# A change to a kernel

A Trainium2 kernel in raw Bass. Each change is traced through the code before it is run; then its result is given, and at the end why.

## The inputs

From the reference program:

~~~python
kernel_name = 'mk_xattn_ffn_d1_seqx_r8_6b2e9e'
~~~

The reference program's inputs, by name, type and shape:

~~~text
x: float32 [32, 128, 128]
ctx_1024: float32 [32, 128, 128]
L0_xattn_Wq: float32 [128, 128]
L0_xattn_bq: float32 [128]
L0_xattn_Wk: float32 [128, 128]
L0_xattn_bk: float32 [128]
L0_xattn_Wv: float32 [128, 128]
L0_xattn_bv: float32 [128]
L0_xattn_Wo: float32 [128, 128]
L0_xattn_bo: float32 [128]
L0_ffn_wqkv: float32 [2, 128, 1536]
L0_ffn_q_scale: float32 [2, 64]
L0_ffn_k_scale: float32 [2, 64]
L0_ffn_wo: float32 [2, 512, 128]
L0_ffn_ln_g: float32 [2, 128]
L0_ffn_ln_b: float32 [2, 128]
L0_ffn_w1: float32 [2, 128, 682]
L0_ffn_b1: float32 [2, 682]
L0_ffn_w2: float32 [2, 341, 128]
L0_ffn_b2: float32 [2, 128]
~~~

## The kernel

This version passes the check below. Parts that the changes do not touch are left out, as marked.

~~~python
from contextlib import ExitStack
import concourse.bass as bass
from concourse import mybir
fp32 = mybir.dt.float32
bf16 = mybir.dt.bfloat16
ALU = mybir.AluOpType
ACT = mybir.ActivationFunctionType
AX = mybir.AxisListType
LEAD = 4
class Signal:
    def __init__(self, sem, per):
        self.sem, self.per = sem, per
def after(signal, g, k=None):
    return (g + LEAD) * signal.per + (signal.per if k is None else k)
def pipeline(eng, step, count, lags):
    head = lags + lags % 2
    for t in range(head):
        step(t, t % 2, lambda lag, t=t: lag <= t)
    with eng.Fori(head // 2, count // 2) as pair:
        step(2 * pair, 0, lambda lag: True)
        step(2 * pair + 1, 1, lambda lag: True)
    for t in range(count, count + lags):
        step(t, t % 2, lambda lag, t=t: t - lag < count)
def build(nc, ins, out):
    x, ctx_in = ins["x"], ins["ctx_1024"]
    NS, T, D = x.shape
    HX, DX = 16, 8
    HL, DL = 8, 64
    LAYERS = ins["L0_ffn_wqkv"].shape[0]
    INNER = HL * DL
    HID = ins["L0_ffn_w2"].shape[1]
    NJ = (HID + 127) // 128
    REST = HID - 128 * (NJ - 1)
    CH = 4
    EPS = 1e-5
    SCALE_X = float(DX) ** -0.5
    SCALE_L = 8.0
    NG, GW, SLOTS = HX // 2, 2 * DX, 6
    KG = SLOTS * GW
    HIGH, MID, LOW = (slice(0, 3), slice(2, 5)), (slice(3, 6, 2), slice(0, 6, 5)), (4, 1)
    X_STAT, X_PROJ, X_ROT, X_SCORE, X_WEIGH, X_OUT, X_Y = range(7)
    L_PROJ, L_ROT, L_SCORE, L_WEIGH = range(4)
    F_STAT, F_NORM, F_UP, F_DOWN = range(4)
    with ExitStack() as ctx:
        def sb(name, shape, dt=fp32):
            return ctx.enter_context(nc.sbuf_tensor(name, shape, dt))
        def signal(name, per=1):
            return Signal(ctx.enter_context(nc.semaphore(name)), per)
# ... lines 49 to 63 left out
        wx = sb("wx", [128, 4, D])
# ... lines 65 to 82 left out
        hT = sb("hT", [128, 2, 2, 128])
# ... lines 84 to 104 left out
        probT = sb("probT", [128, HX, 128])
        rsum = sb("rsum", [128, HL])
        rsx = sb("rsx", [128, 128])
        o_sb = sb("o_sb", [128, INNER])
        oT = sb("oT", [128, INNER])
        yb = sb("yb", [128, 2, D])
        gate = sb("gate", [128, 2, NJ, 128])
        hid = sb("hid", [128, 2, NJ, 128])
        ps = ctx.enter_context(nc.psum_tensor("ps", [128, 8, 512], fp32))
        S = lambda n: ctx.enter_context(nc.semaphore(n))
# ... lines 115 to 120 left out
        x_tr, x_trc, x_proj, x_vproj = (signal(n) for n in ("x_tr", "x_trc", "x_proj", "x_vproj"))
        x_bias, x_v = signal("x_bias"), signal("x_v", 2)
        x_t, x_rot, x_bo = signal("x_t", 3), signal("x_rot"), signal("x_bo")
        x_hi, x_rest, x_mid, x_lo = signal("x_hi", 2), signal("x_rest"), signal("x_mid", 2), signal("x_lo", 2)
        x_qkt, x_qkc = signal("x_qkt", 4), signal("x_qkc", 4)
        x_s, x_max = signal("x_s", HX // CH), signal("x_max", HX // CH)
        x_topp, x_topt, x_toptc = signal("x_topp", 4), signal("x_topt"), signal("x_toptc")
        x_st, x_exp, x_pv = (signal(n, HX // CH) for n in ("x_st", "x_exp", "x_pv"))
        x_rsum, x_o, x_wo, x_res = signal("x_rsum", 2), signal("x_o", 2), signal("x_wo"), signal("x_res")
        x_stat2, x_mv2, x_ve2, x_rstd2 = (signal(n) for n in ("x_stat2", "x_mv2", "x_ve2", "x_rstd2"))
        y_in = signal("y_in")
        l_yb, l_ht, l_htc = signal("l_yb"), signal("l_ht"), signal("l_htc", 2)
        l_qk, l_vp = signal("l_qk"), signal("l_vp")
        l_raw, l_sq, l_v, l_ss, l_ssc, l_rn = (signal(n) for n in ("l_raw", "l_sq", "l_v", "l_ss", "l_ssc", "l_rn"))
        l_t2, l_t1, l_add, l_rot = signal("l_t2", 2), signal("l_t1"), signal("l_add"), signal("l_rot")
        l_qkt, l_qktc = signal("l_qkt"), signal("l_qktc")
        l_s, l_max, l_sub, l_exp, l_pt, l_ptc, l_pv, l_rsum, l_o = (
            signal(n, HL // CH) for n in ("l_s", "l_max", "l_sub", "l_exp", "l_pt", "l_ptc", "l_pv", "l_rsum", "l_o"))
        l_ot, l_otc, l_wo = signal("l_ot"), signal("l_otc"), signal("l_wo")
# ... lines 140 to 142 left out
        f_gate, f_hid, f_w2 = signal("f_gate", NJ), signal("f_hid", NJ), signal("f_w2")
        def begin(eng, *signals):
            for s in signals:
                eng.sem_inc(s.sem, LEAD * s.per)
        def rows(j):
            return 128 if j < NJ - 1 else REST
        def bc(ap, shape):
            return ap.to_broadcast(shape)
        def settle(eng):
            eng.sem_inc(settled, 1)
# ... lines 153 to 156 left out
        N_CONST = len(consts) + 4
        N_WL, N_WF_IN = 2 + 6, 4 + 2 * NJ + 2
        N_SETUP = 10
        @block.sync
        def _(eng):
# ... lines 162 to 169 left out
            def load(t, p):
                eng.dma_start(x_all[:, bass.ds(t, 1), :], x[bass.ds(t, 1), :, :].rearrange("s t d -> t s d"))\
                   .then_inc(x_in[p], 16)
                eng.dma_start(ctxb[:, p:p + 1, :], ctx_in[bass.ds(t, 1), :, :].rearrange("s t d -> t s d"))\
                   .then_inc(ctx_in_sem[p], 16)
# ... lines 175 to 186 left out
            with eng.Fori(0, LAYERS) as layer:
                def of(name):
                    return ins["L0_ffn_" + name][bass.ds(layer, 1)]
# ... lines 190 to 220 left out
                for half in range(2):
                    for j in range(NJ):
                        lo = half * HID + 128 * j
                        eng.dma_start(b1[0:rows(j), half, j:j + 1],
                                      b1row[lo:lo + rows(j)].rearrange("(n a) -> n a", a=1)).then_inc(wf_in, 16)
                for i, name in enumerate(("ln_g", "ln_b")):
                    eng.dma_start(lgb[:, i:i + 1], of(name).rearrange("a d -> d a")).then_inc(wf_in, 16)
            OUT_CHUNKS = 4
# ... lines 229 to 235 left out
        def _(eng):
# ... lines 237 to 245 left out
            def step_x(t, p, active):
                def project_in():
                    g, b = t - X_PROJ, (p - X_PROJ) % 2
                    eng.wait_ge(x_norm.sem, after(x_norm, g))
                    eng.wait_ge(ctx_in_sem[b], 8 * (g - b + 2))
                    eng.wait_ge(x_trc.sem, after(x_trc, g - 1))
                    eng.wait_ge(x_v.sem, after(x_v, g - 2))
                    eng.wait_ge(x_bias.sem, after(x_bias, g - 1))
                    eng.transpose(ps[:, 1, 0:128], xn[:, b, :], ident[:, :])
                    eng.transpose(ps[:, 1, 128:256], ctxb[:, b, :], ident[:, :]).then_inc(x_tr.sem, 1)
                def project_qk():
                    g, b = t - X_PROJ, (p - X_PROJ) % 2
                    eng.wait_ge(x_trc.sem, after(x_trc, g))
                    eng.matmul(ps[:, 1, 256:384], hT[:, b, 0, :], wx[:, 0, :], start=True, stop=True)
                    eng.matmul(ps[:, 1, 384:512], hT[:, b, 1, :], wx[:, 1, :], start=True, stop=True)\
                       .then_inc(x_proj.sem, 1)
                def project_v():
                    g, b = t - X_ROT, (p - X_ROT) % 2
                    eng.wait_ge(x_v.sem, after(x_v, g - 1))
                    eng.wait_ge(x_bias.sem, after(x_bias, g))
                    if active(X_PROJ):
                        eng.wait_ge(x_trc.sem, after(x_trc, g + 1))
                    eng.matmul(ps[:, 1, 0:128], hT[:, b, 1, :], wx[:, 2, :], start=True, stop=True)\
                       .then_inc(x_vproj.sem, 1)
                def parts_T(i):
                    g, b = t - X_SCORE, (p - X_SCORE) % 2
                    eng.wait_ge(x_lo.sem, after(x_lo, g))
                    eng.wait_ge(x_qkc.sem, after(x_qkc, g - 1, i + 3))
                    for n in range(4):
                        mm = eng.matmul(ps[0:KG, 2 + i % 2, n * 128:(n + 1) * 128],
                                        parts[:, b, i // 2, (i % 2) * 4 + n, :, :].rearrange("p s d -> p (s d)"),
                                        identb[:, :], start=True, stop=True)
                    mm.then_inc(x_qkt.sem, 1)
                def scores(c):
                    g, b = t - X_SCORE, (p - X_SCORE) % 2
                    eng.wait_ge(x_qkc.sem, after(x_qkc, g, 3 + c // 2))
                    eng.wait_ge(x_max.sem, after(x_max, g - 1, c + 3))
                    for n in range(2):
                        mm = eng.matmul(ps[:, 4 + c % 2, n * 256:(n + 1) * 256], qx[:, b, 2 * c + n, :],
                                        kx[:, b, 2 * c + n, :, :].rearrange("p a b -> p (a b)"), start=True, stop=True)
                    mm.then_inc(x_s.sem, 1)
                def maxima_T():
                    g = t - X_WEIGH
                    eng.wait_ge(x_topp.sem, after(x_topp, g))
                    eng.wait_ge(x_exp.sem, after(x_exp, g - 1))
                    eng.matmul(ps[0:3 * HX, 0, 0:128], topp[:, :, :].rearrange("p s h -> p (s h)"), identb[:, :],
                               start=True, stop=True).then_inc(x_topt.sem, 1)
                def scores_T(c):
                    g, b = t - X_WEIGH, (p - X_WEIGH) % 2
                    if c == 0:
                        eng.wait_ge(x_toptc.sem, after(x_toptc, g))
                    if c < HX // CH:
                        eng.wait_ge(x_exp.sem, after(x_exp, g - 1, c + 3))
                    if c > 0:
                        eng.wait_ge(x_exp.sem, after(x_exp, g, c))
                    if c == 1:
                        eng.wait_ge(x_v.sem, after(x_v, g))
                        eng.wait_ge(x_res.sem, after(x_res, g - 1))
                    for i in range(CH):
                        h, hv = c * CH + i, (c - 1) * CH + i
                        if c < HX // CH:
                            dst = ps[:, 6 * (1 - c % 2), i * 128:(i + 1) * 128]
                            eng.matmul(dst, sel[:, h, :], topT[:, :], start=True, stop=False)
                            st = eng.matmul(dst, kx[:, b, h // 2, h % 2, :], qx[:, b, h // 2, :],
                                            start=False, stop=True)
                            if i == CH - 1:
                                st.then_inc(x_st.sem, 1)
                        if c > 0:
                            s, n = hv // (HX // 2), hv % (HX // 2)
                            pv = eng.matmul(ps[:, 7, s * 128:(s + 1) * 128],
                                            vx[:, b, s, n * 128:(n + 1) * 128], probT[:, hv, :],
                                            start=(n == 0), stop=(n == HX // 2 - 1))
                            if i == CH - 1:
                                pv.then_inc(x_pv.sem, 1)
                def project_out():
                    g = t - X_OUT
                    eng.wait_ge(x_o.sem, after(x_o, g))
                    eng.matmul(ps[:, 7, 384:512], oT[:, 0:128], wx[:, 3, :], start=True, stop=True)\
                       .then_inc(x_wo.sem, 1)
                if active(X_SCORE):
                    parts_T(0)
                    parts_T(1)
                if active(X_WEIGH):
                    maxima_T()
                if active(X_SCORE):
                    parts_T(2)
                if active(X_WEIGH):
                    scores_T(0)
                if active(X_SCORE):
                    parts_T(3)
                if active(X_PROJ):
                    project_in()
                if active(X_OUT):
                    project_out()
                if active(X_WEIGH):
                    scores_T(1)
                if active(X_SCORE):
                    scores(0)
                if active(X_ROT):
                    project_v()
                if active(X_PROJ):
                    project_qk()
                if active(X_WEIGH):
                    scores_T(2)
                if active(X_SCORE):
                    scores(1)
                if active(X_WEIGH):
                    scores_T(3)
                if active(X_SCORE):
                    scores(2)
                    scores(3)
                if active(X_WEIGH):
                    scores_T(4)
            pipeline(eng, step_x, NS, X_Y)
            with eng.Fori(0, LAYERS) as layer:
                base = layer * NS
                def step_l(t, p, active):
                    def tokens_T():
                        g, b = base + t - L_PROJ, (p - L_PROJ) % 2
                        eng.wait_ge(l_yb.sem, after(l_yb, g))
                        eng.wait_ge(l_htc.sem, after(l_htc, g - 1))
                        eng.transpose(ps[:, 0, 0:128], yb[:, b, :], ident[:, :]).then_inc(l_ht.sem, 1)
                    def project_qk():
                        g, b = base + t - L_PROJ, (p - L_PROJ) % 2
                        eng.wait_ge(l_htc.sem, after(l_htc, g))
                        eng.wait_ge(l_sq.sem, after(l_sq, g - 1))
                        for c in range(2):
                            mm = eng.matmul(ps[:, 1 + c, :], hT[:, b, 0, :], wqkv[:, c * INNER:(c + 1) * INNER],
                                            start=True, stop=True)
                        mm.then_inc(l_qk.sem, 1)
                    def project_v():
                        g, b = base + t - L_ROT, (p - L_ROT) % 2
                        eng.wait_ge(l_htc.sem, after(l_htc, g))
                        eng.wait_ge(l_v.sem, after(l_v, g - 1))
                        eng.matmul(ps[:, 3, :], hT[:, b, 0, :], wqkv[:, 2 * INNER:3 * INNER],
                                   start=True, stop=True).then_inc(l_vp.sem, 1)
                    def qk_T():
                        g, b = base + t - L_SCORE, (p - L_SCORE) % 2
# ... lines 384 to 389 left out
                    def scores():
                        g, b = base + t - L_SCORE, (p - L_SCORE) % 2
                        eng.wait_ge(l_qktc.sem, after(l_qktc, g))
                        for c in range(2):
                            eng.matmul(ps[:, 4 + c, :], identb[:, :], bandm[:, :], start=True, stop=True)
                        for h in range(HL):
                            r, c, s = DL * (h % 2), h % 2, h // 2
                            q = qkT[r:r + DL, b, s * 128:(s + 1) * 128]
                            k = qkT[r:r + DL, b, INNER + s * 128:INNER + (s + 1) * 128]
                            mm = eng.matmul(ps[:, 4 + c, s * 128:(s + 1) * 128], q, k,
                                            start=False, stop=True, skip_group_check=True)
                            if s == CH - 1:
                                mm.then_inc(l_s.sem, 1)
# ... lines 403 to 429 left out
                    def project_out():
                        g = base + t - L_WEIGH
                        eng.wait_ge(l_otc.sem, after(l_otc, g))
                        NB = INNER // 128
                        for i in range(NB):
                            mm = eng.matmul(ps[:, 7, 0:128], oT[:, i * 128:(i + 1) * 128], wol[:, i, :],
                                            start=(i == 0), stop=(i == NB - 1))
                        mm.then_inc(l_wo.sem, 1)
# ... lines 438 to 461 left out
                    def shift():
                        g, b = base + t - F_STAT, (p - F_STAT) % 2
                        eng.wait_ge(f_yb.sem, after(f_yb, g))
                        eng.wait_ge(f_norm.sem, after(f_norm, g - 2))
                        eng.matmul(ps[:, 5 * b, 0:D // 2], shiftm[:, :], yb[:, b, D // 2:D], start=True, stop=True)\
                           .then_inc(f_sh.sem, 1)
                    def tokens_T():
                        g, b = base + t - F_NORM, (p - F_NORM) % 2
                        eng.wait_ge(f_norm.sem, after(f_norm, g))
                        eng.wait_ge(f_tc.sem, after(f_tc, g - 1))
                        eng.transpose(ps[:, 1, 0:128], xn[:, b, :], ident[:, :]).then_inc(f_t.sem, 1)
# ... lines 473 to 500 left out
                pipeline(eng, step_f, NS, F_DOWN)
        @block.scalar
        def _(eng):
            begin(eng, x_trc, x_hi, x_qkc, x_toptc, x_exp, l_htc, l_raw, l_sq, l_v, l_qktc, l_exp, l_ptc, l_otc,
                  f_tc, f_gate)
            eng.wait_ge(setup_t, 1)
            eng.activation(wx[:, :, :].rearrange("p a b -> p (a b)"), ps[:, 0, :], ACT.Copy).then_inc(setup_e, 1)
            def step_x(t, p, active):
                def tokens_T():
                    g, b = t - X_PROJ, (p - X_PROJ) % 2
                    eng.wait_ge(x_tr.sem, after(x_tr, g))
                    eng.wait_ge(x_proj.sem, after(x_proj, g - 2))
                    eng.wait_ge(x_vproj.sem, after(x_vproj, g - 2))
                    eng.activation(hT[:, b, :, :].rearrange("p a b -> p (a b)"), ps[:, 1, 0:256], ACT.Copy)\
                       .then_inc(x_trc.sem, 1)
                def high_parts(i):
                    g, b = t - X_ROT, (p - X_ROT) % 2
                    eng.wait_ge(x_rot.sem, after(x_rot, g))
                    eng.wait_ge(x_qkt.sem, after(x_qkt, g - 2))
                    eng.activation(parts[:, b, i, :, HIGH[i], :],
                                   bc(rot[:, b, i * D:(i + 1) * D].rearrange("p (g d) -> p g d", d=GW).unsqueeze(2),
                                      [128, NG, 3, GW]), ACT.Copy).then_inc(x_hi.sem, 1)
                def parts_T(i):
                    g, b = t - X_SCORE, (p - X_SCORE) % 2
                    eng.wait_ge(x_qkt.sem, after(x_qkt, g, i + 1))
                    eng.wait_ge(x_st.sem, after(x_st, g - 2))
                    n = 4 * (i % 2)
                    src = ps[0:KG, 2 + i % 2, :].rearrange("p (g t) -> p g t", t=128)
                    if i < 2:
                        eng.activation(qx[:, b, n:n + 4, :], src, ACT.Copy).then_inc(x_qkc.sem, 1)
                    else:
                        eng.activation(kx[:, b, n:n + 4, 0, :], src, ACT.Copy, scale=gmask[0:KG, 0:1])
                        eng.activation(kx[:, b, n:n + 4, 1, :], src, ACT.Copy, scale=gmask[0:KG, 1:2])\
                           .then_inc(x_qkc.sem, 1)
                def maxima_T():
                    g = t - X_WEIGH
                    eng.wait_ge(x_topt.sem, after(x_topt, g))
                    eng.wait_ge(x_st.sem, after(x_st, g - 1))
                    eng.activation(topT[:, :], ps[0:3 * HX, 0, 0:128], ACT.Copy).then_inc(x_toptc.sem, 1)
                def exps(c):
                    g = t - X_WEIGH
                    eng.wait_ge(x_st.sem, after(x_st, g, c + 1))
                    eng.wait_ge(x_pv.sem, after(x_pv, g - 1, c + 1))
                    eng.activation(probT[:, c * CH:(c + 1) * CH, :].rearrange("p a b -> p (a b)"),
                                   ps[:, 6 * (1 - c % 2), :], ACT.Exp, scale=SCALE_X).then_inc(x_exp.sem, 1)
                if active(X_SCORE):
                    parts_T(0)
                    parts_T(1)
                if active(X_WEIGH):
                    maxima_T()
                if active(X_SCORE):
                    parts_T(2)
                if active(X_WEIGH):
                    exps(0)
                if active(X_SCORE):
                    parts_T(3)
                if active(X_PROJ):
                    tokens_T()
                if active(X_WEIGH):
                    exps(1)
                if active(X_ROT):
# ... lines 562 to 567 left out
            with eng.Fori(0, LAYERS) as layer:
                base = layer * NS
                def step_l(t, p, active):
                    def tokens_T():
                        g, b = base + t - L_PROJ, (p - L_PROJ) % 2
                        eng.wait_ge(l_ht.sem, after(l_ht, g))
                        eng.wait_ge(l_vp.sem, after(l_vp, g - 2))
                        H = D // 2
                        eng.activation(hT[0:H, b, 0, :], ps[0:H, 0, 0:128], ACT.Copy).then_inc(l_htc.sem, 1)
                        eng.activation(hT[H:D, b, 0, 1:128], ps[H:D, 0, 0:127], ACT.Copy).then_inc(l_htc.sem, 1)
                    def prob_T(c):
                        g = base + t - L_WEIGH
                        eng.wait_ge(l_pt.sem, after(l_pt, g, c + 1))
                        eng.wait_ge(l_pv.sem, after(l_pv, g - 1, c + 1))
                        eng.activation(probT[:, c * CH:(c + 1) * CH, :].rearrange("p a b -> p (a b)"),
                                       ps[:, 6 + c, :], ACT.Copy).then_inc(l_ptc.sem, 1)
                    def raw_qk():
                        g, b = base + t - L_PROJ, (p - L_PROJ) % 2
                        eng.wait_ge(l_qk.sem, after(l_qk, g))
                        eng.wait_ge(l_t1.sem, after(l_t1, g - 2))
                        eng.wait_ge(l_t2.sem, after(l_t2, g - 2))
                        eng.activation(raw[:, b, :, :].rearrange("p a b -> p (a b)"),
                                       ps[:, 1:3, :].rearrange("p a b -> p (a b)"), ACT.Copy).then_inc(l_raw.sem, 1)
                    def square_qk():
                        g = base + t - L_PROJ
                        eng.wait_ge(l_ss.sem, after(l_ss, g - 1))
                        eng.activation(sq[:, :], ps[:, 1:3, :].rearrange("p a b -> p (a b)"), ACT.Square)\
                           .then_inc(l_sq.sem, 1)
                    def value():
                        g, b = base + t - L_ROT, (p - L_ROT) % 2
                        eng.wait_ge(l_vp.sem, after(l_vp, g))
                        eng.wait_ge(l_pv.sem, after(l_pv, g - 2))
                        eng.activation(vl[:, b, :, 0:DL], ps[:, 3, :].rearrange("p (h d) -> p h d", d=DL), ACT.Copy)\
                           .then_inc(l_v.sem, 1)
                    def qk_T():
                        g, b = base + t - L_SCORE, (p - L_SCORE) % 2
                        eng.wait_ge(l_qkt.sem, after(l_qkt, g))
                        eng.wait_ge(l_s.sem, after(l_s, g - 2))
                        eng.activation(qkT[:, b, :], ps[:, 4:6, :].rearrange("p a b -> p (a b)"), ACT.Copy)\
                           .then_inc(l_qktc.sem, 1)
                    def exps(c):
                        g, b = base + t - L_SCORE, (p - L_SCORE) % 2
                        eng.wait_ge(l_sub.sem, after(l_sub, g, c + 1))
                        s = prob[:, b, c * CH:(c + 1) * CH, :].rearrange("p a b -> p (a b)")
                        eng.activation(s, s, ACT.Exp, scale=SCALE_L).then_inc(l_exp.sem, 1)
                    def o_T():
                        g = base + t - L_WEIGH
                        eng.wait_ge(l_ot.sem, after(l_ot, g))
                        eng.wait_ge(l_wo.sem, after(l_wo, g - 1))
                        eng.activation(oT[:, :], ps[:, 6, :], ACT.Copy).then_inc(l_otc.sem, 1)
# ... lines 618 to 638 left out
                    def tokens_T():
                        g, b = base + t - F_NORM, (p - F_NORM) % 2
                        eng.wait_ge(f_t.sem, after(f_t, g))
                        eng.wait_ge(f_w1.sem, after(f_w1, g - 2))
                        eng.activation(hT[:, b, 0, :], ps[:, 1, 0:128], ACT.Identity, scale=lgb[:, 0:1],
                                       bias=lgb[:, 1:2]).then_inc(f_tc.sem, 1)
# ... lines 645 to 658 left out
        def _(eng):
# ... lines 660 to 671 left out
            eng.tensor_copy(identb[:, :], ident[:, :]).then_inc(setup_v, 1)
            eng.tensor_copy(sel[:, :, :], bc(selin[:, :].unsqueeze(2), [3 * HX, HX, 128])).then_inc(setup_v, 1)
            eng.tensor_copy(bandm[:, :].rearrange("p (a b) -> p a b", a=CH),
                            bc(sq[:, 0:128].unsqueeze(1), [128, CH, 128])).then_inc(setup_v, 1)
            eng.wait_ge(setup_v, N_SETUP)
            def step_x(t, p, active):
                def stats(k):
                    g, b = t - X_STAT, (p - X_STAT) % 2
                    if k == 0:
                        eng.wait_ge(x_in[b], 8 * (g - b + 2))
                        settle(eng)
                        eng.bn_stats(st[:, b, 0, :], x_all[:, bass.ds(t, 1), :]).then_inc(x_stat.sem, 1)
                    if k == 1:
                        eng.wait_ge(x_stat.sem, after(x_stat, g))
                        settle(eng)
                        eng.bn_aggr(mv[:, b, :], st[:, b, 0, :]).then_inc(x_mv.sem, 1)
                    if k == 2:
                        eng.wait_ge(x_mv.sem, after(x_mv, g))
                        eng.wait_ge(x_rstd.sem, after(x_rstd, g - 2))
                        eng.tensor_scalar(ve[:, b, :], mv[:, b, 1:2], EPS, None, ALU.add).then_inc(x_ve.sem, 1)
                def normalise():
                    g, b = t - X_PROJ, (p - X_PROJ) % 2
                    eng.wait_ge(x_rstd.sem, after(x_rstd, g))
                    eng.wait_ge(x_tr.sem, after(x_tr, g - 2))
                    eng.tensor_scalar(xn[:, b, :].unsqueeze(1), x_all[:, bass.ds(g, 1), :], mv[:, b, 0:1],
                                      rstd[:, b, :], ALU.subtract, ALU.mult).then_inc(x_norm.sem, 1)
                def bias_qk():
                    g = t - X_PROJ
                    eng.wait_ge(x_proj.sem, after(x_proj, g))
                    eng.wait_ge(x_t.sem, after(x_t, g - 1))
                    eng.tensor_tensor(raw[:, 0, 0, 0:256], ps[:, 1, 256:512], biasx[:, 0:256], ALU.add)\
                       .then_inc(x_bias.sem, 1)
                def bias_v():
                    g, b = t - X_ROT, (p - X_ROT) % 2
                    eng.wait_ge(x_vproj.sem, after(x_vproj, g))
                    eng.wait_ge(x_pv.sem, after(x_pv, g - 2))
                    for s in range(2):
                        lo = 64 * s
                        eng.tensor_tensor(vdiag[:, b, s, :, lo:lo + DX],
                                          ps[:, 1, lo:lo + 64].rearrange("p (h d) -> p h d", d=DX),
                                          biasx[:, 256 + lo:320 + lo].rearrange("p (h d) -> p h d", d=DX), ALU.add)\
                           .then_inc(x_v.sem, 1)
                def rotate():
                    g, b = t - X_ROT, (p - X_ROT) % 2
                    eng.wait_ge(x_t.sem, after(x_t, g))
                    eng.wait_ge(x_rest.sem, after(x_rest, g - 2))
                    eng.tensor_tensor(rot[:, b, 0:256], t1[:, b, 0, 0:256], t2[:, b, 0, 0:256], ALU.add)\
                       .then_inc(x_rot.sem, 1)
                def remainder():
                    g, b = t - X_ROT, (p - X_ROT) % 2
                    eng.wait_ge(x_hi.sem, after(x_hi, g))
                    eng.wait_ge(x_lo.sem, after(x_lo, g - 1))
                    eng.tensor_tensor(rest[:, :].rearrange("p (a g d) -> p a g d", a=2, d=GW),
                                      rot[:, b, 0:256].rearrange("p (a g d) -> p a g d", a=2, d=GW),
                                      parts[:, b, :, :, 2, :], ALU.subtract).then_inc(x_rest.sem, 1)
                def middle_parts(i):
                    g, b = t - X_ROT, (p - X_ROT) % 2
                    eng.wait_ge(x_rest.sem, after(x_rest, g))
                    eng.tensor_copy(parts[:, b, i, :, MID[i], :],
                                    bc(rest[:, i * D:(i + 1) * D].rearrange("p (g d) -> p g d", d=GW).unsqueeze(2),
                                       [128, NG, 2, GW])).then_inc(x_mid.sem, 1)
                def low_parts(i):
                    g, b = t - X_ROT, (p - X_ROT) % 2
                    eng.wait_ge(x_mid.sem, after(x_mid, g, i + 1))
                    eng.tensor_tensor(parts[:, b, i, :, LOW[i], :],
                                      rest[:, i * D:(i + 1) * D].rearrange("p (g d) -> p g d", d=GW),
                                      parts[:, b, i, :, 5, :], ALU.subtract).then_inc(x_lo.sem, 1)
                def maxima(c):
                    g, b = t - X_SCORE, (p - X_SCORE) % 2
                    eng.wait_ge(x_s.sem, after(x_s, g, c + 1))
                    if c == 0:
                        eng.wait_ge(x_topp.sem, after(x_topp, g - 2))
                    eng.tensor_reduce(top[:, b, c * CH:(c + 1) * CH],
                                      ps[:, 4 + c % 2, :].rearrange("p (h k) -> p h k", k=128), AX.X, ALU.max)\
                       .then_inc(x_max.sem, 1)
                def inv_sums(s):
                    g = t - X_OUT
                    eng.wait_ge(x_pv.sem, after(x_pv, g))
                    eng.wait_ge(x_o.sem, after(x_o, g - 1))
                    eng.reciprocal(rsx[64 * s:64 * (s + 1), :], ps[64 * (1 - s):64 * (2 - s), 7, s * 128:(s + 1) * 128])\
                       .then_inc(x_rsum.sem, 1)
                def o_norm(s):
                    g = t - X_OUT
                    eng.wait_ge(x_rsum.sem, after(x_rsum, g, s + 1))
                    eng.wait_ge(x_wo.sem, after(x_wo, g - 1))
                    rows_s = slice(64 * s, 64 * (s + 1))
                    eng.tensor_tensor(oT[rows_s, 0:128], ps[rows_s, 7, s * 128:(s + 1) * 128], rsx[rows_s, :],
                                      ALU.mult).then_inc(x_o.sem, 1)
                def residual():
                    g = t - X_OUT
                    eng.wait_ge(x_wo.sem, after(x_wo, g))
                    eng.wait_ge(x_bo.sem, after(x_bo, g))
                    xi = x_all[:, bass.ds(g, 1), :]
                    eng.tensor_tensor(xi, ps[:, 7, 384:512].unsqueeze(1), xi, ALU.add).then_inc(x_res.sem, 1)
                def stats2(k):
                    g, b = t - X_Y, (p - X_Y) % 2
                    if k == 0:
                        eng.wait_ge(x_res.sem, after(x_res, g))
                        settle(eng)
                        eng.bn_stats(st2[:, b, :], x_all[:, bass.ds(g, 1), :]).then_inc(x_stat2.sem, 1)
                    if k == 1:
                        eng.wait_ge(x_stat2.sem, after(x_stat2, g))
                        settle(eng)
                        eng.bn_aggr(mv2[:, b, :], st2[:, b, :]).then_inc(x_mv2.sem, 1)
                    if k == 2:
                        eng.wait_ge(x_mv2.sem, after(x_mv2, g))
                        eng.wait_ge(x_rstd2.sem, after(x_rstd2, g - 2))
                        eng.tensor_scalar(ve2[:, b, :], mv2[:, b, 1:2], EPS, None, ALU.add).then_inc(x_ve2.sem, 1)
                def normalise_y():
                    g, b = t - X_Y, (p - X_Y) % 2
                    eng.wait_ge(x_rstd2.sem, after(x_rstd2, g))
                    eng.tensor_scalar(y_all[:, bass.ds(g, 1), :], x_all[:, bass.ds(g, 1), :],
                                      mv2[:, b, 0:1], rstd2[:, b, :], ALU.subtract, ALU.mult).then_inc(y_in.sem, 1)
                if active(X_PROJ):
                    normalise()
                if active(X_OUT):
                    inv_sums(0)
                    inv_sums(1)
                    o_norm(0)
                    o_norm(1)
                if active(X_ROT):
                    rotate()
                if active(X_STAT):
                    stats(0)
                if active(X_Y):
                    stats2(0)
                if active(X_OUT):
                    residual()
                if active(X_STAT):
                    stats(1)
                if active(X_Y):
                    stats2(1)
                if active(X_ROT):
                    remainder()
                if active(X_STAT):
                    stats(2)
                if active(X_Y):
                    stats2(2)
                if active(X_ROT):
                    middle_parts(0)
                    middle_parts(1)
                if active(X_SCORE):
                    maxima(0)
                if active(X_ROT):
                    low_parts(0)
                    low_parts(1)
                if active(X_PROJ):
                    bias_qk()
                if active(X_SCORE):
                    maxima(1)
                if active(X_Y):
                    normalise_y()
                if active(X_SCORE):
                    maxima(2)
                    maxima(3)
                if active(X_ROT):
                    bias_v()
            pipeline(eng, step_x, NS, X_Y)
            with eng.Fori(0, LAYERS) as layer:
                base = layer * NS
                eng.memset(hT[:, :, 0, 0:1], 0.0).then_inc(shift_zero, 1)
                eng.wait_ge(wl_in, (layer + 1) * (16 * N_WL))
                eng.wait_ge(l_t2.sem, after(l_t2, base - 1))
                for i in range(4):
                    eng.tensor_tensor(tab[:, i, :], ropel[:, i, :], scales[:, i, :], ALU.mult).then_inc(tab_ready, 1)
                eng.wait_ge(tab_ready, (layer + 1) * 4)
                def step_l(t, p, active):
                    flat = t1[:, 0, :, :].rearrange("p a b -> p (a b)")
                    def cosines():
                        g, b = base + t - L_ROT, (p - L_ROT) % 2
                        eng.wait_ge(l_raw.sem, after(l_raw, g))
                        eng.wait_ge(l_rot.sem, after(l_rot, g - 1))
                        eng.tensor_tensor(t1[:, 0, :, :].rearrange("p a (h d) -> p a h d", d=DL),
# ... lines 845 to 847 left out
                    def squares():
                        g, b = base + t - L_ROT, (p - L_ROT) % 2
                        eng.wait_ge(l_sq.sem, after(l_sq, g))
                        eng.wait_ge(l_ssc.sem, after(l_ssc, g - 2))
                        eng.tensor_reduce(ss[:, b, :], sq[:, :].rearrange("p (h d) -> p h d", d=DL), AX.X, ALU.add)\
                           .then_inc(l_ss.sem, 1)
                    def add_sines():
                        g, b = base + t - L_ROT, (p - L_ROT) % 2
                        eng.wait_ge(l_t1.sem, after(l_t1, g))
                        eng.wait_ge(l_t2.sem, after(l_t2, g))
                        eng.tensor_tensor(flat, flat, t2[:, b, :, :].rearrange("p a b -> p (a b)"), ALU.add)\
                           .then_inc(l_add.sem, 1)
# ... lines 860 to 868 left out
                    def maxima(c):
                        g, b = base + t - L_SCORE, (p - L_SCORE) % 2
                        eng.wait_ge(l_s.sem, after(l_s, g, c + 1))
                        eng.tensor_reduce(top[:, b, c * CH:(c + 1) * CH],
                                          ps[:, 4 + c, :].rearrange("p (h k) -> p h k", k=128), AX.X, ALU.max)\
                           .then_inc(l_max.sem, 1)
# ... lines 875 to 882 left out
                    def inv_sums(c):
                        g = base + t - L_WEIGH
                        o = ps[:, 6 + c, 0:CH * (DL + 1)].rearrange("p (h d) -> p h d", d=DL + 1)
                        eng.wait_ge(l_pv.sem, after(l_pv, g, c + 1))
                        eng.reciprocal(rsum[:, c * CH:(c + 1) * CH].unsqueeze(2), o[:, :, DL:DL + 1])\
                           .then_inc(l_rsum.sem, 1)
                    def o_norm(c):
                        g = base + t - L_WEIGH
                        o = ps[:, 6 + c, 0:CH * (DL + 1)].rearrange("p (h d) -> p h d", d=DL + 1)
                        eng.wait_ge(l_rsum.sem, after(l_rsum, g, c + 1))
                        eng.wait_ge(l_ot.sem, after(l_ot, g - 1))
                        eng.tensor_tensor(o_sb[:, :].rearrange("p (s c d) -> p c s d", c=2, d=DL)[:, c, :, :],
                                          o[:, :, 0:DL],
                                          bc(rsum[:, c * CH:(c + 1) * CH].unsqueeze(2), [128, CH, DL]),
                                          ALU.mult).then_inc(l_o.sem, 1)
                    def residual():
                        g = base + t - L_WEIGH
                        yi = y_all[:, bass.ds(t - L_WEIGH, 1), :]
                        eng.wait_ge(l_wo.sem, after(l_wo, g))
                        eng.wait_ge(l_yb.sem, after(l_yb, g))
                        eng.tensor_tensor(yi, ps[:, 7, 0:128].unsqueeze(1), yi, ALU.add).then_inc(y_attn.sem, 1)
# ... lines 904 to 922 left out
                def step_f(t, p, active):
                    H = D // 2
                    def stats(k):
                        g, b = base + t - F_STAT, (p - F_STAT) % 2
                        if k == 0:
                            eng.wait_ge(f_sh.sem, after(f_sh, g))
                            settle(eng)
                            eng.bn_stats(st[:, b, 0, :], yb[:, b, 0:H])
                            eng.bn_stats(st[:, b, 1, :], ps[:, 5 * b, 0:H]).then_inc(f_stat.sem, 1)
                        if k == 1:
                            eng.wait_ge(f_stat.sem, after(f_stat, g))
                            settle(eng)
                            eng.bn_aggr(mv[:, b, :], st[:, b, :, :].rearrange("p a b -> p (a b)"))\
                               .then_inc(f_mv.sem, 1)
                        if k == 2:
                            eng.wait_ge(f_mv.sem, after(f_mv, g))
                            eng.wait_ge(f_rstd.sem, after(f_rstd, g - 2))
                            eng.tensor_scalar(ve[:, b, :], mv[:, b, 1:2], EPS, None, ALU.add).then_inc(f_ve.sem, 1)
                    def normalise():
                        g, b = base + t - F_NORM, (p - F_NORM) % 2
                        eng.wait_ge(f_rstd.sem, after(f_rstd, g))
                        eng.wait_ge(f_t.sem, after(f_t, g - 2))
                        eng.tensor_scalar(xn[:, b, 0:H], yb[:, b, 0:H], mv[:, b, 0:1], rstd[:, b, :],
                                          ALU.subtract, ALU.mult).then_inc(f_norm.sem, 1)
                        eng.tensor_scalar(xn[:, b, H:D], ps[:, 5 * b, 0:H], mv[:, b, 0:1], rstd[:, b, :],
                                          ALU.subtract, ALU.mult).then_inc(f_norm.sem, 1)
# ... lines 949 to 958 left out
                    def residual():
                        g = base + t - F_DOWN
                        yi = y_all[:, bass.ds(t - F_DOWN, 1), :]
                        eng.wait_ge(f_w2.sem, after(f_w2, g))
                        eng.wait_ge(f_yb.sem, after(f_yb, g))
                        eng.tensor_tensor(yi, ps[:, 4, 0:128].unsqueeze(1), yi, ALU.add).then_inc(y_in.sem, 1)
# ... lines 965 to 990 left out
                def inv_std():
                    g, b = t - X_STAT, (p - X_STAT) % 2
                    eng.wait_ge(x_ve.sem, after(x_ve, g))
                    eng.wait_ge(x_norm.sem, after(x_norm, g - 2))
                    eng.tensor_tensor(rstd[:, b, :], ve[:, b, :], nhalf[:, 0:1], ALU.pow).then_inc(x_rstd.sem, 1)
# ... lines 996 to 1021 left out
                def add_bo():
                    g = t - X_ROT
                    xi = x_all[:, bass.ds(g, 1), :]
                    eng.wait_ge(x_norm.sem, after(x_norm, g))
                    eng.tensor_tensor(xi, xi, box[:, :].unsqueeze(1), ALU.add).then_inc(x_bo.sem, 1)
                def inv_std2():
                    g, b = t - X_Y, (p - X_Y) % 2
                    eng.wait_ge(x_ve2.sem, after(x_ve2, g))
                    eng.wait_ge(y_in.sem, after(y_in, g - 2))
                    eng.tensor_tensor(rstd2[:, b, :], ve2[:, b, :], nhalf[:, 0:1], ALU.pow).then_inc(x_rstd2.sem, 1)
# ... lines 1032 to 1085 left out
                    def inv_std():
                        g, b = base + t - F_STAT, (p - F_STAT) % 2
                        eng.wait_ge(f_ve.sem, after(f_ve, g))
                        eng.wait_ge(f_norm.sem, after(f_norm, g - 2))
                        eng.tensor_tensor(rstd[:, b, :], ve[:, b, :], nhalf[:, 0:1], ALU.pow).then_inc(f_rstd.sem, 1)
# ... lines 1091 to 1094 left out
_INS = ["x", "ctx_1024", "L0_xattn_Wq", "L0_xattn_bq", "L0_xattn_Wk", "L0_xattn_bk", "L0_xattn_Wv", "L0_xattn_bv",
# ... lines 1096 to 1125 left out
def kernel(**inputs):
# ... lines 1127 to 1132 left out
    ins = {name: nc.dram_tensor(name + "_dram", a.shape, mybir.dt.from_np(a.dtype), kind="ExternalInput").ap()
           for name, a in arrays.items()}
    out = nc.dram_tensor("out_dram", inputs["x"].shape, fp32, kind="ExternalOutput").ap()
# ... lines 1136 to 1139 left out
~~~

## The check

Each version is built for the chip and then run in the instruction-level simulator with its race detector on. The run must end, and the outputs must be finite and agree with the reference within bounds. A version can fail by a data race, a semaphore race, a deadlock, NaN or inf, wrong values, a read of memory that it has not written, or a refusal by the build. The simulator fills memory that was never written with NaN and refuses most reads of bytes that still belong to an earlier tile.

## Change 1, to the kernel above

~~~diff
--- before.py
+++ after.py
@@ -105,6 +105,7 @@
         probT = sb("probT", [128, HX, 128])
         rsum = sb("rsum", [128, HL])
         rsx = sb("rsx", [128, 128])
+        ox = sb("ox", [128, 2, 128])
         o_sb = sb("o_sb", [128, INNER])
         oT = sb("oT", [128, INNER])
         yb = sb("yb", [128, 2, D])
@@ -126,7 +127,7 @@
         x_s, x_max = signal("x_s", HX // CH), signal("x_max", HX // CH)
         x_topp, x_topt, x_toptc = signal("x_topp", 4), signal("x_topt"), signal("x_toptc")
         x_st, x_exp, x_pv = (signal(n, HX // CH) for n in ("x_st", "x_exp", "x_pv"))
-        x_rsum, x_o, x_wo, x_res = signal("x_rsum", 2), signal("x_o", 2), signal("x_wo"), signal("x_res")
+        x_pvc, x_rsum, x_o, x_wo, x_res = signal("x_pvc", 4), signal("x_rsum"), signal("x_o"), signal("x_wo"), signal("x_res")
         x_stat2, x_mv2, x_ve2, x_rstd2 = (signal(n) for n in ("x_stat2", "x_mv2", "x_ve2", "x_rstd2"))
         y_in = signal("y_in")
         l_yb, l_ht, l_htc = signal("l_yb"), signal("l_ht"), signal("l_htc", 2)
@@ -251,6 +252,8 @@
                     eng.wait_ge(x_trc.sem, after(x_trc, g - 1))
                     eng.wait_ge(x_v.sem, after(x_v, g - 2))
                     eng.wait_ge(x_bias.sem, after(x_bias, g - 1))
+                    if active(X_Y):
+                        eng.wait_ge(x_res.sem, after(x_res, g - 5))
                     eng.transpose(ps[:, 1, 0:128], xn[:, b, :], ident[:, :])
                     eng.transpose(ps[:, 1, 128:256], ctxb[:, b, :], ident[:, :]).then_inc(x_tr.sem, 1)
                 def project_qk():
@@ -300,7 +303,7 @@
                         eng.wait_ge(x_exp.sem, after(x_exp, g, c))
                     if c == 1:
                         eng.wait_ge(x_v.sem, after(x_v, g))
-                        eng.wait_ge(x_res.sem, after(x_res, g - 1))
+                        eng.wait_ge(x_pvc.sem, after(x_pvc, g - 1))
                     for i in range(CH):
                         h, hv = c * CH + i, (c - 1) * CH + i
                         if c < HX // CH:
@@ -320,11 +323,18 @@
                 def project_out():
                     g = t - X_OUT
                     eng.wait_ge(x_o.sem, after(x_o, g))
-                    eng.matmul(ps[:, 7, 384:512], oT[:, 0:128], wx[:, 3, :], start=True, stop=True)\
+                    eng.wait_ge(x_res.sem, after(x_res, g - 1))
+                    if active(X_ROT):
+                        eng.wait_ge(x_v.sem, after(x_v, g + 2))
+                    if active(X_PROJ):
+                        eng.wait_ge(x_trc.sem, after(x_trc, g + 4))
+                    eng.matmul(ps[:, 1, 128:256], oT[:, 0:128], wx[:, 3, :], start=True, stop=True)\
                        .then_inc(x_wo.sem, 1)
                 if active(X_SCORE):
                     parts_T(0)
                     parts_T(1)
+                if active(X_PROJ):
+                    project_in()
                 if active(X_WEIGH):
                     maxima_T()
                 if active(X_SCORE):
@@ -333,28 +343,25 @@
                     scores_T(0)
                 if active(X_SCORE):
                     parts_T(3)
-                if active(X_PROJ):
-                    project_in()
+                    scores(0)
+                if active(X_WEIGH):
+                    scores_T(1)
+                if active(X_SCORE):
+                    scores(1)
                 if active(X_OUT):
                     project_out()
-                if active(X_WEIGH):
-                    scores_T(1)
-                if active(X_SCORE):
-                    scores(0)
                 if active(X_ROT):
                     project_v()
                 if active(X_PROJ):
                     project_qk()
+                if active(X_SCORE):
+                    scores(2)
                 if active(X_WEIGH):
                     scores_T(2)
                 if active(X_SCORE):
-                    scores(1)
+                    scores(3)
                 if active(X_WEIGH):
                     scores_T(3)
-                if active(X_SCORE):
-                    scores(2)
-                    scores(3)
-                if active(X_WEIGH):
                     scores_T(4)
             pipeline(eng, step_x, NS, X_Y)
             with eng.Fori(0, LAYERS) as layer:
@@ -501,7 +508,7 @@
                 pipeline(eng, step_f, NS, F_DOWN)
         @block.scalar
         def _(eng):
-            begin(eng, x_trc, x_hi, x_qkc, x_toptc, x_exp, l_htc, l_raw, l_sq, l_v, l_qktc, l_exp, l_ptc, l_otc,
+            begin(eng, x_trc, x_hi, x_qkc, x_toptc, x_exp, x_pvc, l_htc, l_raw, l_sq, l_v, l_qktc, l_exp, l_ptc, l_otc,
                   f_tc, f_gate)
             eng.wait_ge(setup_t, 1)
             eng.activation(wx[:, :, :].rearrange("p a b -> p (a b)"), ps[:, 0, :], ACT.Copy).then_inc(setup_e, 1)
@@ -543,19 +550,30 @@
                     eng.wait_ge(x_pv.sem, after(x_pv, g - 1, c + 1))
                     eng.activation(probT[:, c * CH:(c + 1) * CH, :].rearrange("p a b -> p (a b)"),
                                    ps[:, 6 * (1 - c % 2), :], ACT.Exp, scale=SCALE_X).then_inc(x_exp.sem, 1)
+                def outputs():
+                    g = t - X_OUT
+                    eng.wait_ge(x_pv.sem, after(x_pv, g))
+                    eng.wait_ge(x_o.sem, after(x_o, g - 1))
+                    for s in range(2):
+                        own, other = slice(64 * s, 64 * (s + 1)), slice(64 * (1 - s), 64 * (2 - s))
+                        for i, part in enumerate((own, other)):
+                            eng.activation(ox[own, i, :], ps[part, 7, s * 128:(s + 1) * 128], ACT.Copy)\
+                               .then_inc(x_pvc.sem, 1)
                 if active(X_SCORE):
                     parts_T(0)
                     parts_T(1)
+                if active(X_OUT):
+                    outputs()
                 if active(X_WEIGH):
                     maxima_T()
                 if active(X_SCORE):
                     parts_T(2)
+                if active(X_PROJ):
+                    tokens_T()
                 if active(X_WEIGH):
                     exps(0)
                 if active(X_SCORE):
                     parts_T(3)
-                if active(X_PROJ):
-                    tokens_T()
                 if active(X_WEIGH):
                     exps(1)
                 if active(X_ROT):
@@ -744,25 +762,22 @@
                     eng.tensor_reduce(top[:, b, c * CH:(c + 1) * CH],
                                       ps[:, 4 + c % 2, :].rearrange("p (h k) -> p h k", k=128), AX.X, ALU.max)\
                        .then_inc(x_max.sem, 1)
-                def inv_sums(s):
+                def inv_sums():
                     g = t - X_OUT
-                    eng.wait_ge(x_pv.sem, after(x_pv, g))
+                    eng.wait_ge(x_pvc.sem, after(x_pvc, g))
                     eng.wait_ge(x_o.sem, after(x_o, g - 1))
-                    eng.reciprocal(rsx[64 * s:64 * (s + 1), :], ps[64 * (1 - s):64 * (2 - s), 7, s * 128:(s + 1) * 128])\
-                       .then_inc(x_rsum.sem, 1)
-                def o_norm(s):
+                    eng.reciprocal(rsx[:, :], ox[:, 1, :]).then_inc(x_rsum.sem, 1)
+                def o_norm():
                     g = t - X_OUT
-                    eng.wait_ge(x_rsum.sem, after(x_rsum, g, s + 1))
+                    eng.wait_ge(x_rsum.sem, after(x_rsum, g))
                     eng.wait_ge(x_wo.sem, after(x_wo, g - 1))
-                    rows_s = slice(64 * s, 64 * (s + 1))
-                    eng.tensor_tensor(oT[rows_s, 0:128], ps[rows_s, 7, s * 128:(s + 1) * 128], rsx[rows_s, :],
-                                      ALU.mult).then_inc(x_o.sem, 1)
+                    eng.tensor_tensor(oT[:, 0:128], ox[:, 0, :], rsx[:, :], ALU.mult).then_inc(x_o.sem, 1)
                 def residual():
                     g = t - X_OUT
                     eng.wait_ge(x_wo.sem, after(x_wo, g))
                     eng.wait_ge(x_bo.sem, after(x_bo, g))
                     xi = x_all[:, bass.ds(g, 1), :]
-                    eng.tensor_tensor(xi, ps[:, 7, 384:512].unsqueeze(1), xi, ALU.add).then_inc(x_res.sem, 1)
+                    eng.tensor_tensor(xi, ps[:, 1, 128:256].unsqueeze(1), xi, ALU.add).then_inc(x_res.sem, 1)
                 def stats2(k):
                     g, b = t - X_Y, (p - X_Y) % 2
                     if k == 0:
@@ -784,11 +799,6 @@
                                       mv2[:, b, 0:1], rstd2[:, b, :], ALU.subtract, ALU.mult).then_inc(y_in.sem, 1)
                 if active(X_PROJ):
                     normalise()
-                if active(X_OUT):
-                    inv_sums(0)
-                    inv_sums(1)
-                    o_norm(0)
-                    o_norm(1)
                 if active(X_ROT):
                     rotate()
                 if active(X_STAT):
@@ -796,35 +806,38 @@
                 if active(X_Y):
                     stats2(0)
                 if active(X_OUT):
-                    residual()
+                    inv_sums()
+                    o_norm()
                 if active(X_STAT):
                     stats(1)
                 if active(X_Y):
                     stats2(1)
-                if active(X_ROT):
-                    remainder()
+                if active(X_SCORE):
+                    maxima(0)
                 if active(X_STAT):
                     stats(2)
                 if active(X_Y):
                     stats2(2)
+                if active(X_SCORE):
+                    maxima(1)
+                if active(X_ROT):
+                    remainder()
+                if active(X_PROJ):
+                    bias_qk()
+                if active(X_OUT):
+                    residual()
                 if active(X_ROT):
                     middle_parts(0)
                     middle_parts(1)
                 if active(X_SCORE):
-                    maxima(0)
+                    maxima(2)
+                if active(X_Y):
+                    normalise_y()
+                if active(X_SCORE):
+                    maxima(3)
                 if active(X_ROT):
                     low_parts(0)
                     low_parts(1)
-                if active(X_PROJ):
-                    bias_qk()
-                if active(X_SCORE):
-                    maxima(1)
-                if active(X_Y):
-                    normalise_y()
-                if active(X_SCORE):
-                    maxima(2)
-                    maxima(3)
-                if active(X_ROT):
                     bias_v()
             pipeline(eng, step_x, NS, X_Y)
             with eng.Fori(0, LAYERS) as layer:
~~~

### Trace

1. Hunks in order.
 - New SBUF buffer `ox` [128, 2, 128].
 - New signal `x_pvc` per 4; `x_rsum` and `x_o` go from per 2 to per 1.
 - PE `project_in` gains a wait on `x_res` for g - 5.
 - `scores_T(1)` waits on `x_pvc` instead of `x_res`.
 - `project_out` moves from bank 7 columns 384:512 to bank 1 columns 128:256, with waits on `x_res`, `x_v`, `x_trc`.
 - PE order changes: `project_in` goes early; `project_out` goes after `scores(1)`, straight before `project_v`.
 - ScalarE adds `x_pvc` to `begin`, gains `outputs()`, and runs `tokens_T` earlier.
 - VectorE `inv_sums` and `o_norm` become whole-tile and read `ox`; `residual` reads bank 1.
 - VectorE order changes: `bias_qk`, then `residual`; `bias_v` stays last.

2. `ox` contents. For s=0, own is 0:64 and other is 64:128. Thus `ox[0:64,0]` comes from `ps[0:64,7,0:128]` and `ox[0:64,1]` from `ps[64:128,7,0:128]`. For s=1, `ox[64:128,0]` comes from partitions 64:128 and `ox[64:128,1]` from 0:64, both columns 128:256. The old reciprocal read `ps[64*(1-s):64*(2-s), 7, ...]` into rows 64*s, so the values match. All 128 rows of both halves are written before `inv_sums`, which waits for all four increments. ScalarE may read PSUM and write SBUF fp32. Growth is 1 KiB per partition; the total cannot be formed.

3. Counts. `after(x_pvc, g)` is (g+4)*4+4. ScalarE's `begin` adds 16 and `outputs` adds 4 per trip, so g=0 wants 20 and gets 20. `x_rsum` and `x_o` now increment once per trip with per 1, and `begin` scales by `s.per`. The VectorE list of `begin` is left out; those names already existed on VectorE.

4. Reuse of `ox`, `rsx`, `oT`. `outputs` for g waits `x_o` of g-1, whose `o_norm` is the last reader of `ox`. `inv_sums` waits the same before rewriting `rsx`. `o_norm` waits `x_rsum` for g and `x_wo` for g-1, the last reader of `oT`. Closed by those lines.

5. Bank 7. The removed `x_res` wait protected the old 384:512 region and the o reads. Readers of bank 7 in this phase are now only `outputs` on ScalarE. The first write of a new trip is in `scores_T(1)`, after `x_pvc` of g-1. Ordered.

6. Does the new order deadlock? Steady trip t.
 - PE `project_in(t-1)` needs `x_norm(t-1)`, first on VectorE, and `x_v(t-3)`, `x_res(t-6)`, both from trip t-1.
 - `outputs(t-5)` needs `x_pv(t-5)` from trip t-1. `scores_T(1)` needs that plus `exps(0)`, whose `x_st` comes from `scores_T(0)`.
 - `project_out(t-5)` needs `o_norm(t-5)`, placed before `maxima(0)` on VectorE, and `tokens_T(t-1)` on ScalarE, which needs the early `project_in`.
 - `bias_qk` needs `project_qk`, which precedes `scores(2)`. `scores(2)` needs `maxima(0)` and `scores(3)` needs `maxima(1)`, both ahead of `bias_qk` on VectorE.
 - `remainder` needs the high parts of ScalarE after `exps(1)`; `exps(1)` needs only `scores_T(1)`. The exact tail of that ScalarE trip is left out.

 No cycle appears in the printed lines.

7. Bank 1 in a middle trip, say t=10. `project_in` (g=9) waits `x_trc(8)`, `x_v(7)`, `x_bias(8)`, `x_res(4)`: every earlier reader of bank 1. `project_out` (g=5) waits `x_trc(9)`, so ScalarE has read columns 0:256. Then `project_v` (g=8) and `project_qk` (g=9) write bank 1. Could `residual` (g=5) read bank 1 during these writes? Nothing in `project_v` waits on `x_res`. But VectorE runs `bias_qk` first, which waits `x_proj(9)`, after both matmuls; MATMULs complete in program order and VectorE is strict FIFO. `bias_v` follows `residual` and likewise sits behind `x_proj`. The middle trip is ordered through `bias_qk`.

8. First trips. At t=5 `project_out` has g=0 and waits `x_trc(4)`, `x_v(2)`, `x_res(-1)`; all are met by that time. `project_in` at t=6 has g=5 and waits `x_res(0)`. Fine; before t=6 no residual exists that this wait would need to cover.

9. Last trips. `pipeline` runs t=NS..NS+5 with `t - lag < count`. At t=NS, X_PROJ is active (g=NS-1), as in step 7. At t=NS+1, X_PROJ is inactive, while X_ROT (g=NS-1) and X_OUT (g=NS-4) are active. So `bias_qk` is gone, and with it the order that step 7 rested on.
 - PE: `scores(1)`, `project_out(NS-4)` into bank 1 columns 128:256, then `project_v(NS-1)` into bank 1 columns 0:128. `project_v` waits `x_v(NS-2)` and `x_bias(NS-1)`, both increments from trip NS; the `x_trc` wait is skipped. No `x_res` wait.
 - VectorE: `maxima(1)`, `remainder`, then `residual(NS-4)`, which waits `x_wo(NS-4)` and `x_bo`, and reads bank 1 columns 128:256.

 Does anything before `residual` wait on `x_vproj(NS-1)`? Only `bias_v`, later in the same trip. `maxima(1)` waits on `scores(1)`, issued before `project_out`. `remainder` waits `x_hi`, which says nothing of `project_v`. So a TensorE write and a VectorE read of the same bank and same partitions are unordered. The Trainium skill says under PSUM that any two engines on one bank and quadrant collide even on disjoint columns, and that the guard must be by bank. This is a fault.

10. Will the overlap occur in time? `maxima(1)` over 512 columns plus `remainder` may delay `residual` past `project_v`. That is timing, not order; a checker that judges by order reports it, one that needs true overlap may not.

11. Remaining trips. At t=NS+2, `project_out(NS-3)` needs `x_o(NS-3)`, whose `o_norm` follows `bias_v(NS-1)` in VectorE order, so that bank 1 read is done. Later trips have only `project_out`, guarded by `x_res(g-1)`. At entry to the layer phase, `project_qk` writes bank 1; whether it is ordered after `residual(NS-1)` depends on lines partly left out (copy_y among them), so no finding there.

12. Weighing. Values, counts and waits otherwise trace well. The one fault is the epilogue trip NS+1: `residual` reading bank 1 with `project_v` writing it, unordered once `bias_qk` drops out. It would be met as a PSUM bank conflict between TensorE and VectorE. The doubt is whether disjoint columns without real overlap are reported. The forecast is a data race.

Verdict before the run: it fails with a data race (chance of passing: 35 in 100).

### Result

The version failed with a data race.

~~~text
PsumBankConflict: PSUM bank conflict (core 0): DVE READ(ps) and the earlier PE WRITE(ps) both use PSUM bank 1, partitions 0-31, and nothing orders them: the earlier instruction is PE instruction #2375 and engine DVE is only synchronized with PE instructions through #2374.
Prior Instruction I-1107 :  PE Matmult wait:S[x_bias]>=36 out=[dt.float32@ps_set+512:[[4096, 128], [1, 128]]] in=[dt.float32@wx_set+256:[[512, 128], [1, 128]], dt.float32@hT_set+384:[[512, 128], [1, 128]]] start_tensor_calc=True stop_tensor_calc=True tile_size=(128, 128) tile_position=(0, 0)  update:S[x_vproj]++1
Current Instruction I-3527 : DVE TensorTensor wait:S[x_bo]>=33 out=[dt.float32@x_all_set+3584:[[4096, 128], [1, 128]]] in=[dt.float32@ps_set+640:[[4096, 128], [1, 128]], dt.float32@x_all_set+3584:[[4096, 128], [1, 128]]] op=AluOpType.add  update:S[x_res]++1
~~~

## Trying a fix

Step 9 found this. The PE line's `x_bias`>=36 is `project_v` of g=31; the DVE line's `x_bo`>=33 and offset 3584 = 28*128 are `residual` of g=28. Both fall in trip 33, NS+1 with NS=32, and meet in bank 1.

~~~diff
--- before.py
+++ after.py
@@ -269,4 +269,6 @@
                     if active(X_PROJ):
                         eng.wait_ge(x_trc.sem, after(x_trc, g + 1))
+                    else:
+                        eng.wait_ge(x_res.sem, after(x_res, g - 3))
                     eng.matmul(ps[:, 1, 0:128], hT[:, b, 1, :], wx[:, 2, :], start=True, stop=True)\
                        .then_inc(x_vproj.sem, 1)
@@ -365,4 +367,5 @@
                     scores_T(4)
             pipeline(eng, step_x, NS, X_Y)
+            eng.wait_ge(x_res.sem, after(x_res, NS - 1))
             with eng.Fori(0, LAYERS) as layer:
                 base = layer * NS
~~~

In trip 33 alone `project_v` now waits for `residual` of g - 3 = 28. What that `residual` needs from PE is issued earlier, so no cycle shows; in middle trips `bias_qk` would close one, hence the `else`. The wait after `pipeline` orders the layer phase's bank 1 writes after `residual` of 31, which left-out lines likely did already. No count changes. The main risk is a second fault in trips 34 to 37 or at the layer entry. Chance of passing: 88 in 100.

The patched version passed the check.

The run confirms that the patched version completes the check; it was not run on a chip. The `else` wait cures the fault. In trip 33 it holds `project_v`, and the PE instructions behind it, until `residual` and the VectorE work before it are done. Whether the wait after `pipeline` is needed rests on left-out lines behind `l_yb`. No run tested it alone, so it may be more order than needed.

## Why change 1 failed

The rule that decides the case is in the message and on the Trainium skill's PSUM page: engines must be ordered per bank and quadrant, even on disjoint columns. Before the change `project_out` wrote bank 7, and `scores_T(1)` waited on `x_res` before writing there again. A chip raises an error if the accesses overlap and may return wrong data; whether they overlap here is not run.

The trace in hindsight. The forecast was right, and for the right cause; steps 7 and 9 decided it, and both hold. The doubt in steps 10 and 12, whether disjoint columns without shown overlap are reported, is settled: the message says "nothing orders them" and names one bank and its partitions. Step 6 left the ScalarE tail unseen; the failing run reached trip NS+1, so the steady trips did not deadlock. Step 11 left the layer entry open because of left-out lines. The failing run stopped before it, and the patched version passed with a wait added there, so whether that wait is needed stays open.

To carry over. When a result moves into a PSUM bank that other matmuls use, trace the drain trips where a stage goes inactive, and check that in those trips the order between reader and next writer does not rest on that stage's wait.
